# A change to a kernel

A Trainium2 kernel in raw Bass. Each change is traced through the code before it is run; then its result is given, and at the end why.

## The inputs

From the reference program:

~~~python
kernel_name = 'mk_xattn_seq_d1_seqx_r2_fdf5a8'
~~~

The reference program's inputs, by name, type and shape:

~~~text
x: float32 [2, 2048, 512]
ctx_1024: float32 [2, 77, 512]
mask_BxSxS2_bk0: bool [2, 2048, 77]
L0_xattn_qn_w: float32 [512]
L0_xattn_qn_b: float32 [512]
L0_xattn_cn_w: float32 [512]
L0_xattn_cn_b: float32 [512]
L0_xattn_n2_w: float32 [512]
L0_xattn_n2_b: float32 [512]
L0_xattn_q_w: float32 [512, 512]
L0_xattn_kv_w: float32 [512, 1024]
L0_xattn_proj_w: float32 [512, 512]
L0_xattn_proj_b: float32 [512]
L0_xattn_fc1_w: float32 [512, 2048]
L0_xattn_fc1_b: float32 [2048]
L0_xattn_fc2_w: float32 [2048, 512]
L0_xattn_fc2_b: float32 [512]
~~~

## The kernel

This version passes the check below. Parts that the changes do not touch are left out, as marked.

~~~python
import concourse.bass as bass
from concourse import mybir
F32 = mybir.dt.float32
F32R = mybir.dt.float32r
U8 = mybir.dt.uint8
ALU = mybir.AluOpType
ACT = mybir.ActivationFunctionType
AX = mybir.AxisListType
P = 128
EPS = 1e-5
FLT_MAX = 3.4028234663852886e38
HI, LO = 0, 1
# ... lines 13 to 16 left out
    def plus(self, d):
        return Unit(self.q + (self.u + d) // 2, (self.u + d) % 2)
    def slot(self):
        return (self.q % 2) * 2 + self.u
class Count:
    def __init__(self, nc, name, per, start=0):
        self.sem, self.per, self.start = nc.alloc_semaphore(name), per, start
    def after(self, unit, i):
        return unit.q * (2 * self.per) + (unit.u * self.per + self.start + i + 1)
    def wait(self, eng, unit, i):
        value = self.after(unit, i)
        if isinstance(value, int) and value <= self.start:
            return
        eng.wait_ge(self.sem, value)
def build_block(nc, x, ctx, mask, qn_w, qn_b, cn_w, cn_b, n2_w, n2_b, q_w, kv_w, proj_w, proj_b,
                fc1_w, fc1_b, fc2_w, fc2_b, out):
    B, N, C = x.shape
    M = ctx.shape[1]
    HID = fc1_w.shape[1]
    H = 16
    D = C // H
    SCALE = D ** -0.5
    KT = C // P
    HG = P // D
    GM = HG * M
    UT = 2
    UN = UT * P
    NU = B * N // UN
    NC = -(-GM // P)
    CH0 = [c * (GM - P) // (NC - 1) for c in range(NC)]
    CH0[-1] = GM - P
    SB = 512
    ST = SB // P
    NS = B * N // SB
    JT = HID // P
# ... lines 52 to 58 left out
    fc1_v = fc1_w.rearrange("(k p) (j n) -> j p k n", p=P, n=P)
    fc2_v = fc2_w.rearrange("(j p) n -> j p n", p=P)
    base = 16512
    top = [base]
    def at(name, shape, dt, offset=None):
        size = 1 if dt is U8 else 4
        for s in shape[1:]:
            size *= s
        if offset is None:
            offset = top[0]
            top[0] += (size + 31) // 32 * 32
# ... lines 70 to 76 stand in the diff
    region1 = top[0]
    wq = [at(f"wq{s}", [P, KT, C], F32R) for s in "hl"]
    kbd = [at(f"kbd{s}", [P, B, KT, GM], F32R) for s in "hl"]
# ... lines 80 to 82 left out
    wp = [at(f"wp{s}", [P, KT, C], F32R) for s in "hl"]
    vbd = [at(f"vbd{s}", [P, B, KT * NC, P], F32R) for s in "hl"]
    S = at("S", [P, 2, UT, H * M], F32)
    PT = [at(f"PT{s}", [P, 2, NC, UN], F32R) for s in "hl"]
# ... lines 87 to 96 left out
    kvw = at("kvw", [P, KT, 2 * C], F32)
    qraw = at("qraw", [P, KT, C], F32)
    praw = at("praw", [P, KT, C], F32)
    cx = at("cx", [P, B, C], F32)
    cxT = at("cxT", [P, KT, B, M], F32)
# ... lines 102 to 111 left out
    w1raw = at("w1raw", [P, 2, KT, P], F32)
    w2raw = at("w2raw", [P, 2, C], F32)
    hhat = at("hhat", [P, C], F32)
    fc2b = at("fc2b", [P, C], F32)
# ... lines 116 to 120 left out
    hve = at("hve", [P, 1], F32)
    hrs = at("hrs", [P, 1], F32)
# ... lines 123 to 129 left out
    w1 = at("w1", [P, JT, 2, KT, P], F32R)
# ... lines 131 to 134 left out
    assert top[0] <= region2 and max(end0, end2) <= 229344, (top[0], region2, end0, end2)
    x2 = [x2_0, x2_1]
    hT = [hT_0, hT_1]
# ... lines 138 to 144 stand in the diff
                                                      ("rows", "ctx", "kw", "vw", "qw", "pw", "projb"))
    d_vbd = [sem("d_vbd0"), sem("d_vbd1")]
    d_x = [sem("d_x0"), sem("d_x1")]
    d_mask = [sem("d_mask0"), sem("d_mask1")]
    d_x2st = sem("d_x2st")
    p_ident, p_half, p_zero, p_crs = (sem(f"p_{n}") for n in ("ident", "half", "zero", "crs"))
    t_cols, v_cols, v_cve, v_ctx, t_ctxT, v_ctxT = (sem(n) for n in
                                                    ("t_cols", "v_cols", "v_cve", "v_ctx", "t_ctxT", "v_ctxT"))
    t_keys, a_keys, v_keys, t_vals, a_vals, v_vals = (sem(n) for n in
                                                      ("t_keys", "a_keys", "v_keys", "t_vals", "a_vals", "v_vals"))
    t_qbias, v_qbias, v_wscale, a_wq, v_wq, a_wp, v_wp = (sem(n) for n in ("t_qbias", "v_qbias", "v_wscale", "a_wq",
                                                                           "v_wq", "a_wp", "v_wp"))
    def count(name, per, start=0):
        return Count(nc, name, per, start)
    t_scores = count("t_scores", UT * KT)
    v_scores = count("v_scores", UT * KT, 2)
# ... lines 161 to 177 left out
    v_q = count("v_q", UT, 2)
    v_bn, v_mv, v_veps = count("v_bn", UT), count("v_mv", UT), count("v_veps", 1)
    p_rstd = count("p_rstd", 1)
    v_xhat = count("v_xhat", UT)
    p_projb = count("p_projb", UT)
    p_neg = count("p_neg", 1)
    counts1 = [v_scores, t_probT, v_probT, t_av, t_proj, v_res, t_q, v_q]
    d_w1 = [sem("d_w1_0"), sem("d_w1_1")]
# ... lines 186 to 195 stand in the diff
    v_glo = count("v_glo", JT)
    t_fc2 = count("t_fc2", JT * ST)
    v_out = count("v_out", ST)
    p_fc2b = count("p_fc2b", ST)
    def f32(ap):
        return ap.bitcast(F32)
    def units(lo, hi, eng, body):
        with eng.Fori(lo // 2, hi // 2) as q:
            for u in range(2):
                body(Unit(q, u))
# ... lines 206 to 218 stand in the diff
        step(static(0), first=True)
        with eng.Fori(0, (NS - 2) // 2) as i:
            step(Unit(i, 1))
            step(Unit(i + 1, 0))
        step(static(NS - 1), last=True)
    last_unit = static(NU - 1)
    s_chain = sem("v_chain")
# ... lines 226 to 233 stand in the diff
        def load_x(n):
            sp.dma_start(xr[:, bass.ds(n.slot(), 1), :, :],
                         x_v[n.u][:, bass.ds(n.q, 1), :, :]).then_inc(d_x[n.u], 16)
# ... lines 237 to 253 stand in the diff
            own = 0 if c == 0 else CH0[c - 1] + P
            r0, r1 = max(h * M, own), min((h + 1) * M, CH0[c] + P)
            if r0 < r1:
                sp.dma_start(
                    f32(vbd[part][r0 - CH0[c]:r1 - CH0[c], b, :, :]).rearrange("p (g c) n -> p g c n", c=NC)[
# ... lines 259 to 264 stand in the diff
        def step(k, more=True):
            v_res.wait(sp, k, UT - 1)
            sp.dma_start(x2_units[k.u][:, bass.ds(k.q, 1), :, :],
                         xr[:, bass.ds(k.slot(), 1), :, :]).then_inc(d_x2st, 16)
            if more:
                sp.wait_ge(d_x2st, k.q * 32 + (k.u * 16 + 16))
# ... lines 271 to 286 stand in the diff
        def store_out(s):
            v_out.wait(sp, s, ST - 1)
# ... lines 289 to 310 stand in the diff
            for s in (Unit(i, 1), Unit(i + 1, 0)):
                store_out(s)
                load_x2(s.plus(2))
# ... lines 314 to 316 left out
        for t in range(ST):
            v_out.wait(sp, static(NS - 1), t)
            sp.dma_start(out_blocks[:, NS - 1, t, :], x2[(NS - 1) % 2][:, t, :]).then_inc(d_out, 16)
        sp.wait_ge(d_out, 16 * (NS - 1 + ST))
    def gpsimd_program(pool):
# ... lines 322 to 325 left out
                           pattern=[[-1, P]], channel_multiplier=1).then_inc(p_ident, 1)
        pool.wait_ge(p_half, 1)
        def power(dst, src, n):
# ... lines 329 to 341 stand in the diff
            if front:
                may_negate(k.plus(2))
            if back:
                add_projb(0)
            if front:
                negative(k.plus(2))
            if back:
                add_projb(1)
            if scores:
                n = k.plus(1)
                v_max.wait(pool, n, 1)
                v = S[:, n.u, 1, :].rearrange("p (h m) -> p h m", h=H)
                pool.tensor_tensor(v, v, nmax[:, n.u, 1, :].unsqueeze(2).to_broadcast([P, H, M]),
                                   ALU.add).then_inc(p_less.sem, 1)
            if norm:
                n = k.plus(3)
# ... lines 358 to 367 stand in the diff
                    v_rsum.wait(pool, n, i)
# ... lines 369 to 403 stand in the diff
            for h2 in range(2):
                for h in range(HG):
                    r = slice(h * D, (h + 1) * D)
                    i = act.activation(kbd[HI][r, :, 2 * h2:2 * h2 + 2, h * M:(h + 1) * M].rearrange("p b g m -> p g b m"),
                                       bank[4 + h2][r, 0:4 * M].rearrange("p (g b m) -> p g b m", g=2, b=B), ACT.Copy)
            i.then_inc(a_keys, 1)
        def values_hi():
            act.wait_ge(t_vals, 1)
# ... lines 412 to 420 stand in the diff
                t_q.wait(act, f.plus(-1), UT - 1)
                act.activation(xT[HI][:, :, t * P:(t + 1) * P], bA[t][:, :].rearrange("p (k n) -> p k n", k=KT),
                               ACT.Copy).then_inc(a_xT.sem, 1)
            def q_hi(h):
                t_q.wait(act, f, h)
                for m in (2 * h, 2 * h + 1):
                    i = act.activation(qT[HI][:, m, :], bA[h][:, (m % 2) * UN:(m % 2 + 1) * UN], ACT.Identity,
                                       bias=qbias[:, m:m + 1])
# ... lines 429 to 438 left out
            def av_hi(g_):
# ... lines 440 to 442 left out
                act.activation(aT[HI][:, g_, :], bV[g_ % 2][:, 0:UN], ACT.Copy).then_inc(a_av.sem, 1)
# ... lines 444 to 456 left out
            if front:
                x_hi(0)
# ... lines 459 to 513 stand in the diff
                t_proj.wait(act, last_unit, UT - 1)
# ... lines 515 to 543 stand in the diff
        i.then_inc(s_chain, 1)
        dve.wait_ge(s_chain, 1)
        for b in range(B):
            i = dve.bn_aggr(cmv[0:M, b, :], cbn[0:M, b, :])
        i.then_inc(s_chain, 1)
        dve.wait_ge(s_chain, 2)
        dve.tensor_scalar(cve[0:M, :], cmv[0:M, :, 1], EPS, None, ALU.add).then_inc(v_cve, 1)
        dve.wait_ge(t_cols, 1)
        dve.tensor_copy(cols[:, :], bank[7][:, 0:40]).then_inc(v_cols, 1)
        dve.wait_ge(v_cols, 1)
        dve.tensor_scalar(wscale[:, :], cols[:, QNW:QNW + KT], SCALE, None, ALU.mult).then_inc(v_wscale, 1)
        dve.wait_ge(p_crs, 1)
        for b in range(B):
# ... lines 557 to 577 stand in the diff
                for h in range(HG):
                    r = slice(h * D, (h + 1) * D)
                    i = dve.tensor_tensor(*(kbd[part][r, :, 2 * h2:2 * h2 + 2, h * M:(h + 1) * M].rearrange(
                        "p b g m -> p g b m") if part == LO else
                        bank[4 + h2][r, 0:4 * M].rearrange("p (g b m) -> p g b m", g=2, b=B) for part in (LO, HI)),
                        f32(kbd[HI][r, :, 2 * h2:2 * h2 + 2, h * M:(h + 1) * M]).rearrange("p b g m -> p g b m"),
                        ALU.subtract)
            i.then_inc(v_keys, 1)
        def values_lo():
            dve.wait_ge(a_vals, 1)
# ... lines 588 to 596 stand in the diff
                if i == 0:
                    p_neg.wait(dve, s, 0)
                    t_probT.wait(dve, s.plus(-2), KT * UT - 1)
                t_scores.wait(dve, s, i)
                dve.tensor_tensor(S[:, s.u, t, g_ * GM:(g_ + 1) * GM].rearrange("p (h m) -> p h m", h=HG),
                                  bS[i % 2][:, 0:GM].rearrange("p (h m) -> p h m", h=HG),
                                  negm[:, s.u, t, :].unsqueeze(1).to_broadcast([P, HG, M]),
                                  ALU.add).then_inc(v_scores.sem, 1)
            def maximum(t):
                v_scores.wait(dve, s, (t + 1) * KT - 1)
                dve.tensor_reduce(nmax[:, s.u, t, :], S[:, s.u, t, :].rearrange("p (h m) -> p h m", h=H), AX.X,
                                  ALU.max, negate=True).then_inc(v_max.sem, 1)
            def x_lo(t):
                a_xT.wait(dve, f, t)
                v = slice(t * P, (t + 1) * P)
                dve.tensor_tensor(xT[LO][:, :, v], bA[t][:, :].rearrange("p (k n) -> p k n", k=KT),
                                  f32(xT[HI][:, :, v]), ALU.subtract).then_inc(v_xT.sem, 1)
# ... lines 614 to 632 left out
            def exp_sum():
                a_exp.wait(dve, s, 0)
                dve.tensor_reduce(esum[:, s.u, 1, :], S[:, s.u, 1, :].rearrange("p (h m) -> p h m", h=H), AX.X,
                                  ALU.add).then_inc(v_esum.sem, 1)
# ... lines 637 to 642 left out
            def stats():
                dve.wait_ge(d_x[n.u], n.q * 16 + 16)
                for t in range(UT):
                    dve.bn_stats(bnst[:, t, :], xr[:, bass.ds(n.slot(), 1), t, :]).then_inc(v_bn.sem, 1)
            def variance():
# ... lines 648 to 650 left out
                dve.tensor_scalar(veps[:, :], mv[:, :, 1], EPS, None, ALU.add).then_inc(v_veps.sem, 1)
            def normed():
                p_rstd.wait(dve, n, 0)
                for t in range(UT):
                    t_xT.wait(dve, n.plus(-1), t)
                    dve.tensor_scalar(xhat[:, t:t + 1, :], xr[:, bass.ds(n.slot(), 1), t, :], mv[:, t, 0:1],
                                      rstd[:, t:t + 1], ALU.subtract, ALU.mult).then_inc(v_xhat.sem, 1)
            def residual(t):
                t_proj.wait(dve, b, t)
# ... lines 660 to 719 stand in the diff
                q_lo(1)
# ... lines 721 to 749 stand in the diff
                              ALU.subtract).then_inc(v_w2, 1)
        def h_stats(n, t):
            if t == 0:
                dve.wait_ge(d_x2[n.u], n.q * 16 + 16)
            dve.bn_stats(hbn[:, :], x2[n.u][:, t, :]).then_inc(v_hbn.sem, 1)
        def h_variance(n, t):
            dve.bn_aggr(hmv[:, :], hbn[:, :]).then_inc(v_hmv.sem, 1)
            v_hmv.wait(dve, n, t)
            dve.tensor_scalar(hve[:, :], hmv[:, 1:2], EPS, None, ALU.add).then_inc(v_hve.sem, 1)
        def h_normed(n, t):
            p_hrs.wait(dve, n, t)
            t_hT.wait(dve, n, t - 1)
            dve.tensor_scalar(hhat[:, :], x2[n.u][:, t, :], hmv[:, 0:1], hrs[:, 0:1], ALU.subtract,
                              ALU.mult).then_inc(v_hhat.sem, 1)
        def h_norm(n, t):
            h_stats(n, t)
            v_hbn.wait(dve, n, t)
            h_variance(n, t)
            h_normed(n, t)
# ... lines 769 to 776 stand in the diff
                t_fc2.wait(dve, n, (JT - 1) * ST + t)
# ... lines 778 to 786 stand in the diff
                dve.tensor_copy(gT[HI][:, j % 4, :], g[:, :]).then_inc(v_ghi.sem, 1)
                norming = not last and j in NORMS
                if norming:
                    h_stats(s.plus(1), NORMS.index(j))
                    v_hbn.wait(dve, s.plus(1), NORMS.index(j))
# ... lines 792 to 800 stand in the diff
                if not last and j - 2 in NORMS:
                    h_lo(s.plus(1), NORMS.index(j - 2))
                if norming:
                    h_variance(s.plus(1), NORMS.index(j))
# ... lines 805 to 809 left out
    def tensor_program(pe):
        pe.wait_ge(d_rows, 16 * 7)
        pe.wait_ge(p_ident, 2)
        pe.transpose(bank[7][:, 0:40], rows[:, :], ident[0:40, 0:40]).then_inc(t_cols, 1)
        pe.wait_ge(v_ctx, 1)
        for b in range(B):
            for k in range(KT):
                i = pe.transpose(bank[2 + b][:, k * M:(k + 1) * M], cx[0:M, b, k * P:(k + 1) * P], ident[0:M, 0:M])
        i.then_inc(t_ctxT, 1)
        def q_bias():
            pe.wait_ge(v_cols, 1)
# ... lines 821 to 831 stand in the diff
                    i = pe.matmul(bank[4 + g_ // 2][:, (g_ % 2) * B * M:(g_ % 2 + 1) * B * M],
# ... lines 833 to 848 stand in the diff
                if i == 0:
                    v_q.wait(pe, s, UT - 1)
                v_scores.wait(pe, s, i - 2)
                for n, (w, d) in enumerate(PRODUCTS):
                    mm = pe.matmul(bS[i % 2][:, 0:GM], qT[d][:, g_, t * P:(t + 1) * P], kbd[w][:, s.u, g_, :],
                                   start=(n == 0), stop=(n == 2))
                mm.then_inc(t_scores.sem, 1)
# ... lines 856 to 861 stand in the diff
            def q(m):
                if m == 0:
                    v_xT.wait(pe, f, UT - 1)
                n = 0
                for c in range(KT):
                    for w, d in PRODUCTS:
                        mm = pe.matmul(bA[m // 2][:, (m % 2) * UN:(m % 2 + 1) * UN], wq[w][:, c, m * P:(m + 1) * P],
                                       xT[d][:, c, :], start=(n == 0), stop=(n == 3 * KT - 1))
                        n += 1
                if m % 2:
                    mm.then_inc(t_q.sem, 1)
            def prob_T(g_):
                for t in range(UT):
# ... lines 875 to 878 left out
                    for c in range(NC):
                        r = g_ * GM + CH0[c]
                        mm = pe.transpose(bT[i % 2][:, c * P:(c + 1) * P], S[:, b.u, t, r:r + P], ident[:, :])
                    mm.then_inc(t_probT.sem, 1)
            def av(g_):
# ... lines 884 to 889 left out
                for c in range(NC):
                    for w, d in PRODUCTS:
                        mm = pe.matmul(bV[g_ % 2][:, 0:UN], vbd[w][:, b.u, g_ * NC + c, :], PT[d][:, g_ % 2, c, :],
                                       start=(n == 0), stop=(n == 3 * NC - 1))
                        n += 1
                mm.then_inc(t_av.sem, 1)
            def proj(t):
                n = 0
                for c in range(KT):
                    if t == 0 and c in (0, KT - 1):
                        v_av.wait(pe, b, KT - 2 + (c > 0))
                    for w, d in PRODUCTS:
                        mm = pe.matmul(bV[t][:, :], aT[d][:, c, t * P:(t + 1) * P], wp[w][:, c, :],
# ... lines 903 to 912 stand in the diff
                for g_ in range(KT):
# ... lines 914 to 922 stand in the diff
                score(1, 0)
# ... lines 924 to 991 stand in the diff
                n = 0
                for c in range(KT):
                    for w, d in PRODUCTS:
                        mm = pe.matmul(bF[j % 2][:, :], w1[:, j, w, c, :], hT[s.u][d][:, c, :],
                                       start=(n == 0), stop=(n == 3 * KT - 1))
                        n += 1
                mm.then_inc(t_fc1.sem, 1)
            def fc2(n, j):
                if first:
                    pe.wait_ge(v_w2, j + 1)
                v_glo.wait(pe, n, j)
                for t in range(ST):
                    if j == 0:
                        v_out.wait(pe, n.plus(-1), t)
                    for i, (w, d) in enumerate(PRODUCTS):
                        mm = pe.matmul(bC[t][:, :], gT[d][:, j % 4, t * P:(t + 1) * P], w2[:, j, w, :],
                                       start=(j == 0 and i == 0), stop=(j == JT - 1 and i == 2))
                    mm.then_inc(t_fc2.sem, 1)
            if first:
# ... lines 1011 to 1018 stand in the diff
                    fc2(s.plus(-1), JT - 2 + j)
                if not last and j - 1 in NORMS:
                    h_T(s.plus(1), NORMS.index(j - 1))
            if first:
                pe.wait_ge(v_w2, JT)
# ... lines 1024 to 1049 left out
~~~

## The check

Each version is built for the chip and then run in the instruction-level simulator with its race detector on. The run must end, and the outputs must be finite and agree with the reference within bounds. A version can fail by a data race, a semaphore race, a deadlock, NaN or inf, wrong values, a read of memory that it has not written, or a refusal by the build. The simulator fills memory that was never written with NaN and refuses most reads of bytes that still belong to an earlier tile. The race detector takes semaphore waits and drains, with what follows from them, as order. Queue order serves between TensorE's matmuls and transposes, except in the row-tile case below; on another engine it does not order a compute instruction's write after an earlier compute instruction's read, whatever the distance. It also counts as data races, when nothing orders them, two engines on one PSUM bank and 32-partition quadrant, reads included; two matmuls from different row tiles of one tiling mode into one bank and quadrant; and two Pool instructions in which different Q7 cores both read or both write the same 16 partitions, the cores being counted from each operand's start partition. A wait on an engine's compute instruction covers its earlier compute instructions. Most reads of SBUF or PSUM bytes last written under another tensor's name are refused, padding included.

## Change 1, to the kernel above

~~~diff
--- before.py
+++ after.py
@@ -70,7 +70,6 @@
         return nc.alloc_sbuf_tensor_at(name, shape, dt, offset=offset)
     ident = at("ident", [P, P], F32)
     cols = at("cols", [P, 40], F32)
-    fc1_bias = at("fc1_bias", [P, JT], F32)
     qbias = at("qbias", [P, KT], F32)
     mhalf = at("mhalf", [P, 4], F32)
     wscale = at("wscale", [P, KT], F32)
@@ -138,7 +137,7 @@
     QNW, QNB, CNW, CNB, N2W, N2B, F1B = (4 * i for i in range(7))
     bank = [nc.alloc_psum_tensor(f"bank{i}", [P, 512], F32) for i in range(8)]
     bA, bS, bT, bV = bank[0:2], bank[2:4], bank[4:6], bank[6:8]
-    bC, bF, bX, bB = [bank[i] for i in (0, 1, 6, 7)], bank[2:4], bank[4], bank[5]
+    bC, bF, bX = [bank[i] for i in (0, 1, 6, 7)], bank[2:4], bank[4]
     def sem(name):
         return nc.alloc_semaphore(name)
     d_rows, d_ctx, d_kw, d_vw, d_qw, d_pw, d_projb = (sem(f"d_{n}") for n in
@@ -186,10 +185,10 @@
     d_w2 = [sem("d_w2_0"), sem("d_w2_1")]
     d_fc2b, d_out = sem("d_fc2b"), sem("d_out")
     d_x2 = [sem("d_x2_0"), sem("d_x2_1")]
-    t_bias, v_bias, a_w1, v_w1, a_w2, v_w2 = (sem(n) for n in ("t_bias", "v_bias", "a_w1", "v_w1", "a_w2", "v_w2"))
+    a_w1, v_w1, a_w2, v_w2 = (sem(n) for n in ("a_w1", "v_w1", "a_w2", "v_w2"))
     v_hbn, v_hmv, v_hve = count("v_hbn", ST), count("v_hmv", ST), count("v_hve", ST)
     p_hrs, v_hhat = count("p_hrs", ST), count("v_hhat", ST)
-    t_hT, a_hT, v_hT = count("t_hT", ST), count("a_hT", ST), count("v_hT", ST)
+    t_hT, a_hy, a_hT, v_hT = count("t_hT", ST), count("a_hy", ST), count("a_hT", ST), count("v_hT", ST)
     t_fc1 = count("t_fc1", JT)
     a_gelu = count("a_gelu", JT)
     v_ghi = count("v_ghi", JT)
@@ -206,13 +205,16 @@
     def static(n):
         return Unit(n // 2, n % 2)
     LOOP = (0, (NU - 4) // 2 * 2)
+    NORM2 = {NU - 4: (None, 0), NU - 3: (None, 1), NU - 2: (2, 3)}
+    W1_AHEAD = 4
     def pipeline(eng, step):
         step(static(-3), norm=True)
-        step(static(-2), front=True, norm=True, keys_too=True)
-        step(static(-1), scores=True, front=True, norm=True, values_too=True)
+        step(static(-2), front=True, norm=True, prep="q")
+        step(static(-1), scores=True, front=True, norm=True, prep="scores")
         units(*LOOP, eng, lambda k: step(k, back=True, scores=True, front=True, norm=True))
         for n in range(LOOP[1], NU):
-            step(static(n), back=True, scores=n + 1 < NU, front=n + 2 < NU, norm=n + 3 < NU, tail=n == NU - 1)
+            step(static(n), back=True, scores=n + 1 < NU, front=n + 2 < NU, norm=n + 3 < NU,
+                 norm2=NORM2.get(n, (None, None)), split=n == NU - 1)
     NORMS = [5 + 2 * t for t in range(ST)]
     assert NORMS[-1] + 2 < JT
     def blocks(eng, step):
@@ -226,8 +228,6 @@
     v_zero = sem("v_zero")
     p_less = count("p_less", 1)
     v_esum = count("v_esum", 1)
-    def bias_bank(j):
-        return bF[j] if j < 2 else bB
     def h_bank(n, t):
         return bank[t % 2] if isinstance(n.q, int) and n.q == 0 and n.u == 0 else bX
     def sync_program(sp):
@@ -237,17 +237,16 @@
         def load_mask(n):
             sp.dma_start(mask_in[:, n.u:n.u + 1, :, :],
                          mask_v[n.u][:, bass.ds(n.q, 1), :, :]).then_inc(d_mask[n.u], 16)
-        load_x(static(0))
         for i, v in enumerate((qn_w, qn_b, cn_w, cn_b, n2_w, n2_b)):
             sp.dma_start(rows[4 * i:4 * i + 4, :], v.rearrange("(k p) -> k p", p=P)).then_inc(d_rows, 16)
         sp.dma_start(rows[24:40, :], fc1_b.rearrange("(k p) -> k p", p=P)).then_inc(d_rows, 16)
-        load_x(static(1))
+        load_x(static(0))
         load_mask(static(0))
         load_mask(static(1))
         sp.dma_start(projb[:, :], proj_b.rearrange("(a c) -> a c", a=1).to_broadcast([P, C])).then_inc(d_projb, 16)
-        for n in (2, 3):
-            sp.wait_ge(d_x[n % 2], 16)
-            load_x(static(n))
+        sp.wait_ge(d_x[0], 16)
+        load_x(static(1))
+        load_x(static(2))
         sp.wait_ge(v_vals, 1)
         sp.wait_ge(p_zero, 2)
         for part, b, h, c in ((part, b, h, c) for b in range(B) for part in (HI, LO) for h in range(HG) for c in range(NC)):
@@ -259,6 +258,8 @@
                         :, :, c, h * D:(h + 1) * D],
                     f32(vtok[part][r0 - h * M:r1 - h * M, b, :]).rearrange("p (g n) -> p g n", g=KT)[
                         :, :, h * D:(h + 1) * D]).then_inc(d_vbd[b], 16)
+        sp.wait_ge(d_x[1], 16)
+        load_x(static(3))
         for n in (2, 3):
             p_neg.wait(sp, static(n - 2), 0)
             load_mask(static(n))
@@ -271,16 +272,14 @@
                 load_x(k.plus(4))
                 load_mask(k.plus(4))
         units(0, NU - 4, sp, step)
-        def load_w(j, which):
-            b = j % 2
-            if which == 1:
-                if j >= 2:
-                    sp.wait_ge(v_w1, j - 1)
-                sp.dma_start(w1raw[:, b, :, :], fc1_v[j]).then_inc(d_w1[b], 16)
-            else:
-                if j >= 2:
-                    sp.wait_ge(v_w2, j - 1)
-                sp.dma_start(w2raw[:, b, :], fc2_v[j]).then_inc(d_w2[b], 16)
+        def load_w1(j):
+            if j >= 2:
+                sp.wait_ge(v_w1, j - 1)
+            sp.dma_start(w1raw[:, j % 2, :, :], fc1_v[j]).then_inc(d_w1[j % 2], 16)
+        def load_w2(j):
+            if j >= 2:
+                sp.wait_ge(v_w2, j - 1)
+            sp.dma_start(w2raw[:, j % 2, :], fc2_v[j]).then_inc(d_w2[j % 2], 16)
         def load_x2(s):
             sp.dma_start(x2[s.u][:, :, :].unsqueeze(1),
                          x2_blocks[:, bass.ds(s.q * 2 + s.u, 1), :, :]).then_inc(d_x2[s.u], 16)
@@ -289,22 +288,23 @@
             sp.dma_start(out_blocks[:, bass.ds(s.q * 2 + s.u, 1), :, :],
                          x2[s.u][:, :, :].unsqueeze(1)).then_inc(d_out, 16)
             sp.wait_ge(d_out, s.q * 32 + (s.u * 16 + 16))
-        step(static(NU - 4), more=False)
         load_x2(static(0))
         sp.dma_start(fc2b[:, :], fc2_b.rearrange("(a c) -> a c", a=1).to_broadcast([P, C])).then_inc(d_fc2b, 16)
         for j in range(2):
-            load_w(j, 1)
-            load_w(j, 2)
-        for n in range(NU - 3, NU):
+            load_w1(j)
+            load_w2(j)
+        for n in range(NU - 4, NU - 1):
             step(static(n), more=False)
+        for j in range(2, W1_AHEAD + 2):
+            load_w1(j)
+        step(static(NU - 1), more=False)
         t_proj.wait(sp, last_unit, UT - 1)
         sp.wait_ge(d_x2st, 16 * NU)
-        load_w(2, 1)
-        load_w(2, 2)
         load_x2(static(1))
-        for j in range(3, JT):
-            load_w(j, 1)
-            load_w(j, 2)
+        for j in range(2, JT):
+            load_w2(j)
+            if j + W1_AHEAD < JT:
+                load_w1(j + W1_AHEAD)
         store_out(static(0))
         load_x2(static(2))
         with sp.Fori(0, (NS - 2) // 2 - 1) as i:
@@ -329,13 +329,16 @@
             return pool.tensor_tensor(dst, src, mhalf[0:n, 0:src.shape[1]], ALU.pow)
         pool.wait_ge(v_cve, 1)
         power(crs[0:M, :], cve[0:M, :], M).then_inc(p_crs, 1)
+        for t in vbd:
+            pool.memset(f32(t[:, :, :, :]).rearrange("p a b c -> p (a b c)"), 0.0).then_inc(p_zero, 1)
         def may_negate(n):
             pool.wait_ge(d_mask[n.u], n.q * 16 + 16)
             v_scores.wait(pool, n.plus(-2), UT * KT - 1)
         def negative(n):
             pool.tensor_scalar(negm[:, n.u, :, :], mask_in[:, n.u, :, :], -FLT_MAX, 1.0, ALU.mult,
                                ALU.mult).then_inc(p_neg.sem, 1)
-        def step(k, back=False, scores=False, front=False, norm=False, keys_too=False, values_too=False, tail=False):
+        def step(k, back=False, scores=False, front=False, norm=False, prep=None,
+                 norm2=(None, None), split=False):
             def add_projb(t):
                 v = xr[:, bass.ds(k.slot(), 1), t, :]
                 pool.tensor_tensor(v, v, projb[:, :].unsqueeze(1), ALU.add).then_inc(p_projb.sem, 1)
@@ -358,10 +361,8 @@
                 v_veps.wait(pool, n, 0)
                 v_xhat.wait(pool, n.plus(-1), UT - 1)
                 power(rstd[:, :], veps[:, :], P).then_inc(p_rstd.sem, 1)
-                if isinstance(k.q, int) and k.q == -2:
-                    for t in vbd:
-                        pool.memset(f32(t[:, :, :, :]).rearrange("p a b c -> p (a b c)"), 0.0).then_inc(p_zero, 1)
-                    pool.wait_ge(d_projb, 16)
+            if norm2[0] is not None:
+                h_norm(static(0), norm2[0])
             if scores:
                 n = k.plus(1)
                 for i, t in enumerate((1, 0)):
@@ -369,35 +370,30 @@
                     v = S[:, n.u, t, :].rearrange("p (h m) -> p h m", h=H)
                     pool.tensor_tensor(v, v, rsum[:, n.u, t, :].unsqueeze(2).to_broadcast([P, H, M]),
                                        ALU.mult).then_inc(p_prob.sem, 1)
+            if prep == "scores":
+                pool.wait_ge(d_projb, 16)
+            if norm2[1] is not None:
+                h_norm(static(0), norm2[1])
+        def h_norm(n, t):
+            v_hve.wait(pool, n, t)
+            power(hrs[:, :], hve[:, :], P).then_inc(p_hrs.sem, 1)
+            if isinstance(n.q, int) and n.q == 0 and n.u == 0 and t == 0:
+                pool.wait_ge(d_fc2b, 16)
+            v_hhat.wait(pool, n, t)
+            v = x2[n.u][:, t, :]
+            pool.tensor_tensor(v, v, fc2b[:, :], ALU.add).then_inc(p_fc2b.sem, 1)
         pipeline(pool, step)
         def step2(s, first=False, last=False):
-            def norm(n, t):
-                v_hve.wait(pool, n, t)
-                power(hrs[:, :], hve[:, :], P).then_inc(p_hrs.sem, 1)
-            def bias(n, t):
-                v_hhat.wait(pool, n, t)
-                v = x2[n.u][:, t, :]
-                pool.tensor_tensor(v, v, fc2b[:, :], ALU.add).then_inc(p_fc2b.sem, 1)
-            if first:
-                pool.wait_ge(d_fc2b, 16)
-                for t in range(ST):
-                    norm(s, t)
-                    bias(s, t)
             for j in range(JT):
                 if not last and j in NORMS:
-                    norm(s.plus(1), NORMS.index(j))
-                    bias(s.plus(1), NORMS.index(j))
+                    h_norm(s.plus(1), NORMS.index(j))
         blocks(pool, step2)
     def scalar_program(act):
         act.dma_start(cx[0:M, :, :], ctx.rearrange("b m c -> m b c")).then_inc(d_ctx, 16)
+        act.dma_start(kvw[:, :, C:2 * C], kv_w[:, C:2 * C].rearrange("(k p) n -> p k n", p=P)).then_inc(d_vw, 16)
+        act.dma_start(kvw[:, :, 0:C], kv_w[:, 0:C].rearrange("(k p) n -> p k n", p=P)).then_inc(d_kw, 16)
         act.dma_start(qraw[:, :, :], q_w.rearrange("(k p) n -> p k n", p=P)).then_inc(d_qw, 16)
-        act.dma_start(kvw[:, :, 0:C], kv_w[:, 0:C].rearrange("(k p) n -> p k n", p=P)).then_inc(d_kw, 16)
-        act.dma_start(kvw[:, :, C:2 * C], kv_w[:, C:2 * C].rearrange("(k p) n -> p k n", p=P)).then_inc(d_vw, 16)
         act.dma_start(praw[:, :, :], proj_w.rearrange("(k p) n -> p k n", p=P)).then_inc(d_pw, 16)
-        act.wait_ge(v_wscale, 1)
-        act.wait_ge(d_qw, 16)
-        for k in range(KT):
-            act.activation(wq[HI][:, k, :], qraw[:, k, :], ACT.Copy, scale=wscale[:, k:k + 1]).then_inc(a_wq, 1)
         def keys_hi():
             act.wait_ge(t_keys, 1)
             act.wait_ge(v_zero, 2)
@@ -412,9 +408,14 @@
             for b in range(B):
                 i = act.activation(vtok[HI][0:M, b, :], bank[6 + b][0:M, :], ACT.Copy)
             i.then_inc(a_vals, 1)
-            act.wait_ge(d_pw, 16)
-            act.activation(wp[HI][:, :, :], praw[:, :, :], ACT.Copy).then_inc(a_wp, 1)
-        def step(k, back=False, scores=False, front=False, norm=False, keys_too=False, values_too=False, tail=False):
+        values_hi()
+        act.wait_ge(v_wscale, 1)
+        act.wait_ge(d_qw, 16)
+        for k in range(KT):
+            act.activation(wq[HI][:, k, :], qraw[:, k, :], ACT.Copy, scale=wscale[:, k:k + 1]).then_inc(a_wq, 1)
+        keys_hi()
+        def step(k, back=False, scores=False, front=False, norm=False, prep=None,
+                 norm2=(None, None), split=False):
             b, s, f = k, k.plus(1), k.plus(2)
             def x_hi(t):
                 t_xT.wait(act, f, t)
@@ -459,55 +460,56 @@
                 x_hi(1)
             if back:
                 prob_hi(0)
-            if tail:
+            if split:
                 w1_hi(0)
             if back:
                 prob_hi(1)
-            if tail:
-                h_hi(static(0), 0)
+            if split:
+                w1_hi(1)
+            if norm2[0] is not None:
+                h_hi(static(0), norm2[0])
             if scores:
                 exps(0, 0, 4)
+            if prep == "q":
+                act.wait_ge(v_qbias, 1)
             if front:
                 q_hi(0)
             if back:
                 av_hi(0)
                 prob_hi(2)
-            if tail:
-                h_hi(static(0), 1)
             if scores:
                 exps(0, 4, 8)
             if back:
                 av_hi(1)
                 prob_hi(3)
-            if tail:
-                h_hi(static(0), 2)
+            if split:
+                w1_hi(2)
             if scores:
                 exps(0, 8, 11)
             if back:
                 av_hi(2)
-            if tail:
-                h_hi(static(0), 3)
             if scores:
                 exp_all(1)
             if front:
                 q_hi(1)
             if back:
                 av_hi(3)
-            if values_too:
-                values_hi()
+            if prep == "scores":
+                act.wait_ge(d_pw, 16)
+                act.activation(wp[HI][:, :, :], praw[:, :, :], ACT.Copy).then_inc(a_wp, 1)
             if scores:
                 exps(0, 11, 16)
-            if keys_too:
-                keys_hi()
+            if norm2[1] is not None:
+                h_hi(static(0), norm2[1])
+            if split:
+                w1_hi(3)
         def w1_hi(j):
             act.wait_ge(d_w1[j % 2], 16 * (j // 2) + 16)
             if j == 0:
                 t_scores.wait(act, last_unit, UT * KT - 1)
-            if j == JT - 3:
+            if j == W1_AHEAD:
                 t_proj.wait(act, last_unit, UT - 1)
-            for k in range(KT):
-                i = act.activation(w1[:, j, HI, k, :], w1raw[:, j % 2, k, :], ACT.Copy, scale=cols[:, N2W + k:N2W + k + 1])
-            i.then_inc(a_w1, 1)
+            act.activation(w1[:, j, HI, :, :], w1raw[:, j % 2, :, :], ACT.Copy).then_inc(a_w1, 1)
         def w2_hi(j):
             act.wait_ge(d_w2[j % 2], 16 * (j // 2) + 16)
             if j == 0:
@@ -515,29 +517,35 @@
             act.activation(w2[:, j, HI, :], w2raw[:, j % 2, :], ACT.Copy).then_inc(a_w2, 1)
         def h_hi(n, t):
             t_hT.wait(act, n, t)
+            for k in range(KT):
+                v = h_bank(n, t)[:, k * P:(k + 1) * P]
+                i = act.activation(v, v, ACT.Identity,
+                                   bias=cols[:, N2B + k:N2B + k + 1], scale=cols[:, N2W + k:N2W + k + 1])
+            i.then_inc(a_hy.sem, 1)
+            a_hy.wait(act, n, t)
             act.activation(hT[n.u][HI][:, :, t * P:(t + 1) * P],
                            h_bank(n, t)[:, :].rearrange("p (k n) -> p k n", k=KT), ACT.Copy).then_inc(a_hT.sem, 1)
         pipeline(act, step)
         def step2(s, first=False, last=False):
             if first:
-                w1_hi(1)
                 w2_hi(0)
-                w2_hi(1)
             for j in range(JT):
                 t_fc1.wait(act, s, j)
                 v_glo.wait(act, s, j - 1)
-                act.activation(g[:, :], bF[j % 2][:, :], ACT.Gelu, bias=fc1_bias[:, j:j + 1]).then_inc(a_gelu.sem, 1)
-                if first and j + 2 < JT:
-                    w1_hi(j + 2)
-                    w2_hi(j + 2)
+                act.activation(g[:, :], bF[j % 2][:, :], ACT.Gelu, bias=cols[:, F1B + j:F1B + j + 1]).then_inc(a_gelu.sem, 1)
+                if first and j + W1_AHEAD < JT:
+                    w1_hi(j + W1_AHEAD)
+                if first and j + 1 < JT:
+                    w2_hi(j + 1)
                 if not last and j - 1 in NORMS:
                     h_hi(s.plus(1), NORMS.index(j - 1))
         blocks(act, step2)
     def vector_program(dve):
         for c in counts1:
             dve.sem_inc(c.sem, c.start)
-        for t in kbd:
-            dve.memset(f32(t[:, :, :, :]).rearrange("p a b c -> p (a b c)"), 0.0).then_inc(v_zero, 1)
+        def zero_keys(part):
+            dve.memset(f32(kbd[part][:, :, :, :]).rearrange("p a b c -> p (a b c)"), 0.0).then_inc(v_zero, 1)
+        zero_keys(HI)
         dve.wait_ge(d_ctx, 16)
         for b in range(B):
             i = dve.bn_stats(cbn[0:M, b, :], cx[0:M, b, :])
@@ -557,21 +565,23 @@
             i = dve.tensor_scalar(cx[0:M, b, :], cx[0:M, b, :], cmv[0:M, b, 0:1], crs[0:M, b:b + 1],
                                   ALU.subtract, ALU.mult)
         i.then_inc(v_ctx, 1)
+        dve.wait_ge(t_ctxT, 1)
+        for b in range(B):
+            for k in range(KT):
+                i = dve.tensor_scalar(cxT[:, k, b, :], bank[2 + b][:, k * M:(k + 1) * M],
+                                      cols[:, CNW + k:CNW + k + 1], cols[:, CNB + k:CNB + k + 1], ALU.mult, ALU.add)
+        i.then_inc(v_ctxT, 1)
+        zero_keys(LO)
         def q_weights():
-            dve.wait_ge(t_ctxT, 1)
-            for b in range(B):
-                for k in range(KT):
-                    i = dve.tensor_scalar(cxT[:, k, b, :], bank[2 + b][:, k * M:(k + 1) * M],
-                                          cols[:, CNW + k:CNW + k + 1], cols[:, CNB + k:CNB + k + 1], ALU.mult, ALU.add)
-            i.then_inc(v_ctxT, 1)
             dve.wait_ge(v_wscale, 1)
             for k in range(KT):
                 dve.wait_ge(a_wq, k + 1)
                 i = dve.scalar_tensor_tensor(out=wq[LO][:, k, :], in0=qraw[:, k, :], scalar=wscale[:, k:k + 1],
                                              in1=f32(wq[HI][:, k, :]), op0=ALU.mult, op1=ALU.subtract)
             i.then_inc(v_wq, 1)
+        def q_bias():
             dve.wait_ge(t_qbias, 1)
-            dve.tensor_scalar(qbias[:, :], bank[6][:, 0:KT], SCALE, None, ALU.mult).then_inc(v_qbias, 1)
+            dve.tensor_scalar(qbias[:, :], bank[2][:, 0:KT], SCALE, None, ALU.mult).then_inc(v_qbias, 1)
         def keys_lo():
             dve.wait_ge(a_keys, 1)
             for h2 in range(2):
@@ -588,9 +598,11 @@
             for b in range(B):
                 i = dve.tensor_tensor(vtok[LO][0:M, b, :], bank[6 + b][0:M, :], f32(vtok[HI][0:M, b, :]), ALU.subtract)
             i.then_inc(v_vals, 1)
+        def proj_weights():
             dve.wait_ge(a_wp, 1)
             dve.tensor_tensor(wp[LO][:, :, :], praw[:, :, :], f32(wp[HI][:, :, :]), ALU.subtract).then_inc(v_wp, 1)
-        def step(k, back=False, scores=False, front=False, norm=False, keys_too=False, values_too=False, tail=False):
+        def step(k, back=False, scores=False, front=False, norm=False, prep=None,
+                 norm2=(None, None), split=False):
             b, s, f, n = k, k.plus(1), k.plus(2), k.plus(3)
             def masked(t, g_):
                 i = t * KT + g_
@@ -660,60 +672,64 @@
                 p_projb.wait(dve, b, t)
                 v = xr[:, bass.ds(b.slot(), 1), t, :]
                 dve.tensor_tensor(v, bV[t][:, :].unsqueeze(1), v, ALU.add).then_inc(v_res.sem, 1)
-            if keys_too:
+            if prep == "q":
+                values_lo()
                 q_weights()
-            if front:
-                x_lo(0)
+                keys_lo()
             if scores:
                 masked(0, 0)
                 masked(0, 1)
             if front:
+                x_lo(0)
                 x_lo(1)
+            if prep == "q":
+                q_bias()
             if scores:
                 masked(0, 2)
                 masked(0, 3)
             if back:
                 prob_lo(0)
-            if tail:
-                h_norm(static(0), 0)
+            if split:
                 w1_lo(0)
+            if norm2[0] is not None:
+                h_norm(static(0), norm2[0])
             if scores:
                 masked(1, 0)
                 masked(1, 1)
                 maximum(0)
             if back:
                 prob_lo(1)
-            if tail:
-                h_lo(static(0), 0)
-                h_norm(static(0), 1)
+            if split:
+                w1_lo(1)
+            if norm2[0] is not None:
+                h_lo(static(0), norm2[0])
             if scores:
                 masked(1, 2)
                 masked(1, 3)
                 maximum(1)
+            if norm2[1] is not None:
+                h_stats(static(0), norm2[1])
             if back:
                 av_lo(0)
                 prob_lo(2)
-            if tail:
-                h_lo(static(0), 1)
-                h_norm(static(0), 2)
+            if norm2[1] is not None:
+                v_hbn.wait(dve, static(0), norm2[1])
+                h_variance(static(0), norm2[1])
             if front:
                 q_lo(0)
             if back:
                 av_lo(1)
                 prob_lo(3)
-            if tail:
-                h_lo(static(0), 2)
-                h_norm(static(0), 3)
+            if split:
+                w1_lo(2)
+            if norm2[1] is not None:
+                h_normed(static(0), norm2[1])
             if norm:
                 stats()
             if back:
                 av_lo(2)
-            if tail:
-                h_lo(static(0), 3)
             if norm:
                 v_bn.wait(dve, n, UT - 1)
-            if scores:
-                exp_sum()
             if norm:
                 variance()
             if front:
@@ -721,29 +737,26 @@
             if back:
                 av_lo(3)
             if scores:
+                exp_sum()
                 recip(1)
-            if values_too:
-                values_lo()
+            if prep == "scores":
+                proj_weights()
             if norm:
                 normed()
             if back:
                 residual(0)
             if scores:
                 recip(0)
+            if norm2[1] is not None:
+                h_lo(static(0), norm2[1])
+            if split:
+                w1_lo(3)
             if back:
                 residual(1)
-            if keys_too:
-                keys_lo()
         def w1_lo(j):
-            dve.wait_ge(t_bias, j + 1)
-            dve.tensor_tensor(fc1_bias[:, j:j + 1], bias_bank(j)[:, j:j + 1], cols[:, F1B + j:F1B + j + 1],
-                              ALU.add).then_inc(v_bias, 1)
             dve.wait_ge(a_w1, j + 1)
-            for k in range(KT):
-                i = dve.scalar_tensor_tensor(out=w1[:, j, LO, k, :], in0=w1raw[:, j % 2, k, :],
-                                             scalar=cols[:, N2W + k:N2W + k + 1], in1=f32(w1[:, j, HI, k, :]),
-                                             op0=ALU.mult, op1=ALU.subtract)
-            i.then_inc(v_w1, 1)
+            dve.tensor_tensor(w1[:, j, LO, :, :], w1raw[:, j % 2, :, :], f32(w1[:, j, HI, :, :]),
+                              ALU.subtract).then_inc(v_w1, 1)
         def w2_lo(j):
             dve.wait_ge(a_w2, j + 1)
             dve.tensor_tensor(w2[:, j, LO, :], w2raw[:, j % 2, :], f32(w2[:, j, HI, :]),
@@ -769,8 +782,7 @@
         def h_lo(n, t):
             a_hT.wait(dve, n, t)
             v = slice(t * P, (t + 1) * P)
-            dve.tensor_tensor(hT[n.u][LO][:, :, v], h_bank(n, t)[:, :].rearrange("p (k n) -> p k n", k=KT),
-                              f32(hT[n.u][HI][:, :, v]), ALU.subtract).then_inc(v_hT.sem, 1)
+            dve.tensor_tensor(hT[n.u][LO][:, :, v], h_bank(n, t)[:, :].rearrange("p (k n) -> p k n", k=KT), f32(hT[n.u][HI][:, :, v]), ALU.subtract).then_inc(v_hT.sem, 1)
         pipeline(dve, step)
         def step2(s, first=False, last=False):
             def output(n, t):
@@ -778,9 +790,7 @@
                 p_fc2b.wait(dve, n, t)
                 dve.tensor_tensor(x2[n.u][:, t, :], bC[t][:, :], x2[n.u][:, t, :], ALU.add).then_inc(v_out.sem, 1)
             if first:
-                w1_lo(1)
                 w2_lo(0)
-                w2_lo(1)
             for j in range(JT):
                 a_gelu.wait(dve, s, j)
                 t_fc2.wait(dve, s, (j - 3) * ST - 1)
@@ -792,9 +802,10 @@
                 v_ghi.wait(dve, s, j)
                 dve.tensor_tensor(gT[LO][:, j % 4, :], g[:, :], f32(gT[HI][:, j % 4, :]),
                                   ALU.subtract).then_inc(v_glo.sem, 1)
-                if first and j + 2 < JT:
-                    w1_lo(j + 2)
-                    w2_lo(j + 2)
+                if first and j + W1_AHEAD < JT:
+                    w1_lo(j + W1_AHEAD)
+                if first and j + 1 < JT:
+                    w2_lo(j + 1)
                 if not first and j == 1:
                     for t in range(ST):
                         output(s.plus(-1), t)
@@ -821,11 +832,10 @@
             pe.wait_ge(d_qw, 16)
             for m in range(KT):
                 for k in range(KT):
-                    i = pe.matmul(bank[6][:, m:m + 1], qraw[:, k, m * P:(m + 1) * P], cols[:, QNB + k:QNB + k + 1],
+                    i = pe.matmul(bank[2][:, m:m + 1], qraw[:, k, m * P:(m + 1) * P], cols[:, QNB + k:QNB + k + 1],
                                   start=(k == 0), stop=(k == KT - 1))
             i.then_inc(t_qbias, 1)
         def keys():
-            pe.wait_ge(v_ctxT, 1)
             pe.wait_ge(d_kw, 16)
             for g_ in range(KT):
                 for k in range(KT):
@@ -833,16 +843,17 @@
                                   kvw[:, k, g_ * P:(g_ + 1) * P], cxT[:, k, :, :].rearrange("p b m -> p (b m)"),
                                   start=(k == 0), stop=(k == KT - 1))
             i.then_inc(t_keys, 1)
-            pe.wait_ge(v_keys, 1)
         def values():
+            pe.wait_ge(v_cols, 1)
+            pe.wait_ge(v_ctxT, 1)
             pe.wait_ge(d_vw, 16)
-            pe.wait_ge(v_qbias, 1)
             for b in range(B):
                 for k in range(KT):
                     i = pe.matmul(bank[6 + b][0:M, :], cxT[:, k, b, :], kvw[:, k, C:2 * C],
                                   start=(k == 0), stop=(k == KT - 1))
             i.then_inc(t_vals, 1)
-        def step(k, back=False, scores=False, front=False, norm=False, keys_too=False, values_too=False, tail=False):
+        def step(k, back=False, scores=False, front=False, norm=False, prep=None,
+                 norm2=(None, None), split=False):
             b, s, f = k, k.plus(1), k.plus(2)
             def score(t, g_):
                 i = t * KT + g_
@@ -856,6 +867,8 @@
             def x_T(t):
                 v_xhat.wait(pe, f, t)
                 v_q.wait(pe, f.plus(-1), t)
+                if t == 0 and norm2 == NORM2[NU - 3]:
+                    v_hT.wait(pe, static(0), 0)
                 for c in range(KT):
                     mm = pe.transpose(bA[t][:, c * P:(c + 1) * P], xhat[:, t, c * P:(c + 1) * P], ident[:, :])
                 mm.then_inc(t_xT.sem, 1)
@@ -903,10 +916,12 @@
                                        start=(n == 0), stop=(n == 3 * KT - 1))
                         n += 1
                 mm.then_inc(t_proj.sem, 1)
+            if prep == "scores":
+                pe.wait_ge(v_keys, 1)
             if front:
                 x_T(0)
                 x_T(1)
-            if keys_too:
+            if prep == "q":
                 q_bias()
                 pe.wait_ge(v_wq, 1)
             if scores:
@@ -914,9 +929,8 @@
                     score(0, g_)
             if back:
                 prob_T(0)
-            if tail:
-                bias(0)
-                bias(1)
+            if norm2[0] is not None:
+                h_T(static(0), norm2[0])
             if front:
                 q(0)
             if scores:
@@ -924,68 +938,51 @@
                 score(1, 1)
             if back:
                 prob_T(1)
-            if tail:
-                h_T(static(0), 0)
             if front:
                 q(1)
             if scores:
                 score(1, 2)
                 score(1, 3)
-            if values_too:
-                values()
             if back:
                 av(0)
                 prob_T(2)
-            if tail:
-                h_T(static(0), 1)
             if front:
                 q(2)
             if back:
                 av(1)
                 prob_T(3)
-            if tail:
-                h_T(static(0), 2)
-            if back:
                 av(2)
-            if tail:
-                h_T(static(0), 3)
             if front:
                 q(3)
             if back:
                 av(3)
+            if norm2[1] is not None:
+                h_T(static(0), norm2[1])
+            if back:
                 proj(0)
                 proj(1)
-            if keys_too:
-                keys()
-            if values_too:
+            if prep == "scores":
                 pe.wait_ge(v_vals, 1)
                 pe.wait_ge(v_wp, 1)
                 for b in range(B):
                     pe.wait_ge(d_vbd[b], 16 * 12)
-        def bias(j):
-            pe.wait_ge(d_w1[j % 2], 16 * (j // 2) + 16)
-            if j == 0:
-                v_scores.wait(pe, last_unit, UT * KT - 1)
-            if j >= 2:
-                pe.wait_ge(v_bias, j)
-            for k in range(KT):
-                mm = pe.matmul(bias_bank(j)[:, j:j + 1], w1raw[:, j % 2, k, :], cols[:, N2B + k:N2B + k + 1],
-                               start=(k == 0), stop=(k == KT - 1))
-            mm.then_inc(t_bias, 1)
         def h_T(n, t):
             v_hhat.wait(pe, n, t)
-            v_hT.wait(pe, n, t - (1 if h_bank(n, t) is bX else 2))
+            if h_bank(n, t) is bX:
+                v_hT.wait(pe, n, t - 1)
+            else:
+                v_hT.wait(pe, n, t - 2)
+                v_q.wait(pe, last_unit.plus(-1) if t == 0 else last_unit, t % 2)
             for c in range(KT):
                 mm = pe.transpose(h_bank(n, t)[:, c * P:(c + 1) * P], hhat[:, c * P:(c + 1) * P], ident[:, :])
             mm.then_inc(t_hT.sem, 1)
-        pe.wait_ge(v_cols, 1)
+        values()
+        keys()
         pipeline(pe, step)
         def step2(s, first=False, last=False):
             def fc1(j):
                 if first:
                     pe.wait_ge(v_w1, j + 1)
-                    if j == 0:
-                        pe.wait_ge(v_bias, 2)
                 if j == 0:
                     v_hT.wait(pe, s, ST - 1)
                 a_gelu.wait(pe, s, j - 2)
@@ -1011,8 +1008,6 @@
                 v_res.wait(pe, last_unit, UT - 1)
             for j in range(JT):
                 fc1(j)
-                if first and j + 2 < JT:
-                    bias(j + 2)
                 if j >= 2:
                     fc2(s, j - 2)
                 elif not first:
~~~

### Trace

1. Hunks in the diff's order.
 - `fc1_bias` goes (SBUF).
 - `bB` (bank 5 alias) goes.
 - Semaphores `t_bias`, `v_bias` go; `a_hy` comes.
 - `NORM2 = {NU - 4: (None, 0), NU - 3: (None, 1), NU - 2: (2, 3)}`, `W1_AHEAD = 4`; `keys_too`/`values_too`/`tail` become `prep`/`norm2`/`split`.
 - `bias_bank` goes.
 - SP: order of `load_x`, split `load_w1`/`load_w2`, `load_x2(static(0))` before unit NU-4's store.
 - Pool: `vbd` memset moved up; block 0's `h_norm` moved into the pipeline at two places.
 - ACT: load order, `values_hi`/`keys_hi` up front, `w1_hi(0..3)` in the split step, `h_hi` scaled in place in PSUM with `a_hy`, Gelu bias from `cols`.
 - DVE: `zero_keys`, context columns up front, `q_bias`, `h_norm` in pieces, `w1_lo` without bias.
 - PE: query bias to bank 2, values and keys before the pipeline, `bias` removed, `h_T` at new places.

2. Setup, context and values. PE runs `values()` after `v_cols` and `v_ctxT`, so bank 7 has been copied out by DVE before the value matmul rewrites it. `keys()` follows on PE and inherits those waits. ACT takes `t_vals`, then `wscale` and `d_qw`, then `t_keys` and `v_zero` 2. DVE issues both `zero_keys` before the pipeline, and nothing there depends on ACT's activations, only on the `cx` load that ACT issues first. DVE in step -2 runs `values_lo`, `q_weights`, `keys_lo`, matching ACT's order. No cycle.

3. Does bank 2 collide? The query bias goes to `bank[2][:, 0:KT]`. DVE's earlier reads of bank 2 are covered by `v_ctxT`. The next writer is `score(0, 0)` for unit 0, which waits `v_q.wait(pe, s, UT - 1)`; DVE reaches that `q_lo(1)` after its `q_bias()`. ACT waits `v_qbias` before `q_hi(0)`. Closed.

4. Input loads. `load_x(static(2))` follows `d_x[0] >= 16`, and `load_x(static(3))` follows `d_x[1] >= 16`, so no two loads are in flight on one of these semaphores. The Trainium skill's DMA page warns about exactly that sharing; these waits answer it. Slots 0 to 3 are distinct.

5. First-layer weights. Loads 0 and 1 are issued early; load 2 waits `v_w1` 1, 3 waits 2, 4 waits 3, 5 waits 4. In the split step DVE supplies 1, 2 and 3, then 4 before `residual(1)`, and SP waits for `v_res` of NU-1 only after load 5. In `step2`, trip 0 does `w1_hi(4)` and `w2_hi(1)`; load 6 waits `v_w1` 5, given by `w1_lo(4)` in the same trip; the last, load 15, waits 14. No hold-up. Pieces 0 to 3 of `w1` take 4 × 4096 bytes = 16384, the size of the two `wq` tensors when C is 512; the offset of `w1` is left out, so the exact overlay is not decided here. `w1_hi(0)` waits the last scores, and `w1_hi(4)` the last projection.

6. PSUM for block 0. `h_bank` gives bank 0 for t = 0, 2 and bank 1 for t = 1, 3. At t = 0 (step NU-4) `h_T` waits `v_q` of unit NU-2, index 0; that unit's queries are made in this step. At NU-3, `x_T(0)` would overwrite bank 0, and `v_hT.wait(pe, static(0), 0)` guards it. t = 1 waits `v_q(NU-1, 1)`; t = 2 and 3 wait `v_hT` of t-2. ACT's in-place `activation(v, v, ...)` is a 4-byte PSUM write, legal for ScalarE, and `a_hy` separates it from the copy; DVE waits `a_hT`. Banks close.

7. `cols` as bias and scale: written by DVE before `v_cols`, and ACT has waited `v_wscale`, which comes later on DVE. `F1B + j` reaches at most 24 + 15 = 39 of 40 columns. Scaling h by N2W and adding N2B before the first layer replaces the folded weight and bias. Values agree.

8. Now the cross-engine order of block 0's normalisation in step NU-4, with `norm2 = (None, 0)` and scores for unit NU-3. DVE order:
 - `h_stats(static(0), 0)`, then `h_variance`, which increments `v_hve` to 1;
 - `q_lo(0)`, `av_lo(1)`, `prob_lo(3)`;
 - `h_normed(static(0), norm2[1])`, which starts with `p_hrs.wait(dve, n, t)`: value 0 + 0 + 0 + 1 = 1;
 - only afterwards `stats()`, and under `if scores:` `exp_sum()`, `recip(1)`, and later `recip(0)`.

9. Who raises `p_hrs`? Only Pool's `power(hrs[:, :], hve[:, :], P).then_inc(p_hrs.sem, 1)` in `h_norm`. Pool's step order: negation and projection bias, the `p_less` subtraction, `rstd`, then `if norm2[0] is not None` (None here, so skipped), then `if scores:` with `n = k.plus(1)` and `v_rsum.wait(pool, n, i)` for i = 0 and 1, and only then `if norm2[1] is not None: h_norm(...)`. So Pool reaches `h_norm(static(0), 0)` after the reciprocal sums of both row tiles of unit NU-3.

10. Could those sums exist before DVE stops at `h_normed`? The body of `recip` is left out. Printed around it: `v_rsum` carries the vector prefix, Pool multiplies by `rsum[:, n.u, t, :]`, and `exp_sum` writes the sums `esum[:, s.u, 1, :]` for t = 1, which a reciprocal needs; `exp_sum` and both `recip` calls stand after `h_normed` in DVE's queue. The Trainium skill's PSUM page gives VectorE a strict FIFO queue, so a later `recip` cannot pass a blocked wait. `v_rsum` is not in `counts1`, so no initial credit comes from that list, and earlier units' increments are below unit NU-3's value.

11. Does any other path raise `p_hrs` or release Pool? In `step2` Pool calls `h_norm` only for `s.plus(1)` after the pipeline, so later. SP, ACT and PE raise neither `p_hrs` nor, by any printed line, `v_rsum`. Hence DVE waits `p_hrs` 1 from Pool, while Pool waits `v_rsum` for unit NU-3 from DVE. A cycle of two, on every schedule.

12. Comparison inside step NU-2: `norm2[0]` = 2 is served by Pool before its `scores` block and by DVE before `recip`, so that half agrees. The `norm2[1]` half disagrees, and repeats at NU-3 and NU-2, though NU-4 is met first.

13. Weighing. Weights, banks, loads and bias columns hold on the printed lines. The `norm2[1]` normalisation sits ahead of the reciprocals on DVE and behind their consumers on Pool. Nothing earlier in steps 2 to 7 fails. The forecast is that the run stops in step NU-4 with DVE and Pool waiting on each other; the hidden body of `recip` is the only remaining doubt.

Verdict before the run: it deadlocks (chance of passing: 5 in 100).

### Result

The version deadlocked.

~~~text
DeadlockException: Deadlock detected!
simulate(): machine quiescent with 22 timeline(s) still parked — deadlock:
  core 0 I-1012: parked on SemWait { wait: SyncWait { sync_type: semaphore, id: 181, ant_name: Some("t_hT"), wait_mode: sem_ge_imm, wait_value: Some(1), wait_reg: None }, receive_overhead_ns: 8 }
  core 0 I-2179: parked on SemWait { wait: SyncWait { sync_type: semaphore, id: 179, ant_name: Some("p_hrs"), wait_mode: sem_ge_imm, wait_value: Some(1), wait_reg: None }, receive_overhead_ns: 7 }
[cut]
~~~

## Trying a fix

Steps 8 to 11 found it: `p_hrs` 1 is DVE's wait, `t_hT` 1 likely ACT's; the rest is cut. Pool's `norm2[1]` call must also precede its `v_veps` wait. Step 12 missed the same slip: Pool's `norm2[0]` call follows `v_max`, DVE's precedes `maximum(1)`. Both move on Pool.

~~~diff
--- before.py
+++ after.py
@@ -351,4 +351,6 @@
             if back:
                 add_projb(1)
+            if norm2[0] is not None:
+                h_norm(static(0), norm2[0])
             if scores:
                 n = k.plus(1)
@@ -357,4 +359,6 @@
                 pool.tensor_tensor(v, v, nmax[:, n.u, 1, :].unsqueeze(2).to_broadcast([P, H, M]),
                                    ALU.add).then_inc(p_less.sem, 1)
+            if norm2[1] is not None:
+                h_norm(static(0), norm2[1])
             if norm:
                 n = k.plus(3)
@@ -362,6 +366,4 @@
                 v_xhat.wait(pool, n.plus(-1), UT - 1)
                 power(rstd[:, :], veps[:, :], P).then_inc(p_rstd.sem, 1)
-            if norm2[0] is not None:
-                h_norm(static(0), norm2[0])
             if scores:
                 n = k.plus(1)
@@ -373,6 +375,4 @@
             if prep == "scores":
                 pool.wait_ge(d_projb, 16)
-            if norm2[1] is not None:
-                h_norm(static(0), norm2[1])
         def h_norm(n, t):
             v_hve.wait(pool, n, t)
~~~

Pool now serves `norm2[0]` before `v_max`, and `norm2[1]` after `p_less` but before `v_veps` and `v_rsum`. That is DVE's order, and the wait on `v_hhat` needs nothing that Pool issues later. Counts keep their order 0 to 3. The remaining risk is the left-out offsets: `x2_0`, `hT_0` or `hhat` may share bytes with tensors still live in step NU-4. The closed wait order outweighs that. Chance of passing: 77 in 100.

The patched version passed the check.

The run confirms that the moved Pool calls end the deadlock without a race or wrong values; the patched version was not run on a chip. The feared overlap of `x2_0`, `hT_0` or `hhat` with live tensors did not show. The patch cures the fault and keeps the change, though Pool's `rstd` in NU-4 now follows `h_norm`. "Steps 8 to 11 found it" is too generous: Pool stops at `v_veps` before `v_rsum`. Neither move was tested alone.

## Why change 1 failed

The rule is that a blocked wait holds everything behind it; it comes from the code and the strict FIFO that the Trainium skill's PSUM page gives VectorE and GpSimdE. In NU-4 `norm` is true, since NU-4+3 < NU. So Pool first meets `v_veps.wait(pool, n, 0)` for unit NU-1, which DVE raises in `variance()`, behind its own blocked `h_normed`. `v_rsum` would be the next such wait.

By the same rule NU-2 held a second cycle: Pool's `v_max` wait stood ahead of `h_norm(static(0), 2)`, while DVE's `maximum(1)` stood behind its own. The first stop hid it, so no run showed it.

Before the change, DVE normalised block 0 in the last step, which has no `scores` or `norm` work, and Pool did its half right after the pipeline. No pipeline wait of Pool's needed anything behind DVE's `h_normed`. A chip would hang too.

The trace in hindsight. Steps 8 and 9 decided it: `h_normed` sits early on DVE, `h_norm` late on Pool. Step 11 is false in "Pool waits `v_rsum` for unit NU-3": Pool stops earlier, at the `v_veps` wait that step 9 passed over as "`rstd`". Step 12 is false in "that half agrees": it compared `norm2[0]` with `recip` and left out `v_max`. The patched version moves that call too, so the second cycle was never run. Step 10 rested on the left-out body of `recip`, which step 13 calls the "only remaining doubt"; the printed `v_veps` pair needs none of it. The results settle that the failing version stops with `p_hrs` wanted at 1, and that the two moves together let it pass.

To carry over. When a two-engine exchange is moved into a software-pipelined step, list every wait ahead of each half on its own queue, and check that the partner reaches the matching increment before it blocks on that exchange.
